# A change to a kernel

A Trainium2 kernel in raw Bass. Each change is traced through the code before it is run; then its result is given, and at the end why.

## The inputs

From the reference program:

~~~python
kernel_name = 'mk_flamingo_gated_d1_seqx_r8_be3f0d'
~~~

The reference program's inputs, by name, type and shape:

~~~text
x: float32 [128, 64, 128]
ctx_1024: float32 [128, 64, 128]
itok_BxS_8_8191: int32 [128, 64]
itok_BxS2_1_8191: int32 [128, 64]
mask_BxSxS2_if1: int32 [128, 64, 64]
g_xattn: float32 [1]
g_ffn: float32 [1]
L0_xattn_W_q: float32 [128, 128]
L0_xattn_W_k: float32 [128, 128]
L0_xattn_W_v: float32 [128, 128]
L0_xattn_W_o: float32 [128, 128]
L0_ffn_gamma: float32 [128]
L0_ffn_beta: float32 [128]
L0_ffn_w_q: float32 [2048, 128]
L0_ffn_keys: float32 [8, 32, 2, 128]
L0_ffn_key_in: float32 [1024, 128]
L0_ffn_key_out: float32 [1024, 128]
~~~

## The kernel

This version passes the check below. Parts that the changes do not touch are left out, as marked.

~~~python
import concourse.bass as bass
from concourse import mybir
from contextlib import ExitStack
import numpy as np
F32 = mybir.dt.float32
BF16 = mybir.dt.bfloat16
F16 = mybir.dt.float16
I32 = mybir.dt.int32
U16 = mybir.dt.uint16
ALU = mybir.AluOpType
ACT = mybir.ActivationFunctionType
AX = mybir.AxisListType
P = 128
B, S, D = 128, 64, 128
T = B * S // P
H, HD = 16, 8
HG = H // 4
HP = H // 2
FH, NK, K8 = 8, 32, 8
LO = NK * NK // P
QROWS, KROWS = 9, 6
ROWS = QROWS + KROWS
G4 = 4
PAIRS = [(a, b) for a in range(K8) for b in range(K8) if (a + 1) * (b + 1) <= K8]
NC = len(PAIRS)
BLOCKS = [(0, slice(0, 1), slice(0, 8)), (8, slice(1, 2), slice(0, 4)), (12, slice(2, 4), slice(0, 2)),
          (16, slice(4, 8), slice(0, 1))]
HALF = P // 2
Q32 = P // 4
MASKED = -1.0e30
EPS = 1e-5
W_SCALE = 2.0 ** 14
W2_SCALE = 2.0 ** 11
QK_SCALE = 2.0 ** 4
SCORE = QK_SCALE ** 2
SLOPES = [float(np.float32((2.0 ** (-8.0 / H)) ** i)) for i in range(1, H + 1)]
def bf16_parts(v):
    out, rest = [], np.asarray(v, np.float32)
    for _ in range(3):
        top = (rest.view(np.uint32) & np.uint32(0xFFFF0000)).view(np.float32)
        out.append(top)
        rest = rest - top
    return out
def shape_constants():
    s = bf16_parts(-np.asarray(SLOPES, np.float32) * np.float32(SCORE))
    slope_rows = np.stack([np.repeat(s[j], S) for _ in range(3) for j in range(3)])
    of_batch = np.zeros((KROWS, P), np.float32)
    of_batch[0:3, 0:S] = 1.0
    of_batch[3:6, S:P] = 1.0
    copy = (np.arange(P) // HD) % 4
    low = -np.stack([copy >= 2, copy % 2 == 1], 1).astype(np.float32)
    return np.ascontiguousarray(slope_rows, np.float32), of_batch, np.ascontiguousarray(low)
def wait(eng, sem, value):
    if not (isinstance(value, int) and value <= 0):
        eng.wait_ge(sem, value)
def steps(eng, body, n, lead=2, tail=2):
    for i in range(lead):
        body(i, i // 2, i % 2)
    with eng.Fori(lead // 2, (n - tail) // 2) as j:
        for par in range(2):
            body(2 * j + par, j, par)
    for i in range(n - tail, n):
        body(i, i // 2, i % 2)
class Chain:
    def __init__(self, eng, sem, start=0):
        self.eng, self.sem, self.base, self.n = eng, sem, start, 0
    def at(self, base):
        self.base, self.n = base, 0
    def add(self, ins):
        self.n += 1
        ins.then_inc(self.sem, 1)
    def settle(self, but=0):
        wait(self.eng, self.sem, self.base + self.n - but)
    def link(self, ins):
        self.add(ins)
        self.settle()
def rows(ap, count):
    s = list(ap.shape)
    return ap.unsqueeze(len(s)).broadcast_to(s + [count])
def gated_block(nc, x, ctx, qpos, kpos, mask, g_x, g_f, wq, wk, wv, wo, gamma, beta, w_ffn, keys,
# ... lines 81 to 85 left out
    krows_d = nc.dram_tensor("krows_d", (B, 3, H * S), BF16, kind="Internal").ap()
    qrows_d = nc.dram_tensor("qrows_d", (B, 3, 3, S), BF16, kind="Internal").ap()
# ... lines 88 to 90 left out
    with es:
        def sb(name, shape, dt=F32):
            return es.enter_context(nc.sbuf_tensor(name, shape, dt))[:]
        def sem(name):
            return es.enter_context(nc.semaphore(name))
        X = sb("X", [P, T, D])
        ZT = sb("ZT", [P, T * P])
# ... lines 98 to 110 left out
        A = sb("A", [P, 2, P, HALF], F16)
        WORDS = 24576
        AR = sb("AR", [P, WORDS])
# ... lines 114 to 145 left out
        E = carve([P, H, S])
        ET = carve([P, HP, P])
# ... lines 148 to 164 left out
        brow_b = zcarve([KROWS, P], BF16)
        carve, at = carver(AR, WORDS)
        iota = carve([P, P, HALF], F16)
        iotaL = carve([P, LO, P], F16)
# ... lines 169 to 171 left out
        w2 = carve([P, T // 2, P], F16)
        shared = at[0]
        zb = [carve([P, 4, D]) for _ in range(2)]
        xs = [carve([P, P]) for _ in range(2)]
        sim = [carve([P, 2, FH, NK]) for _ in range(2)]
        s8 = [carve([P, 2, FH, K8]) for _ in range(2)]
        i8 = carve([P, 2, G4 * FH, K8], U16)
        i8f = carve([P, 2, G4 * FH, K8], F16)
        cand = [carve([P, FH, NC]) for _ in range(2)]
        ccode = carve([P, G4 * FH, NC], F16)
        val = carve([P, G4 * FH, K8])
        pk = carve([P, G4 * FH, K8], U16)
        planes = carve([P, NC, G4 * FH, K8], F16)
        wgt = carve([P, G4 * FH, K8])
        wnorm = carve([P, G4 * FH, K8])
        wsum = carve([P, G4 * FH])
        codeT = carve([P, 2, P], U16)
        codeHL = carve([P, 2, 2, P], U16)
        wRest = carve([P, 2, P])
        wFull = carve([P, 2, P])
        carve, at = carver(AR, WORDS, shared)
        Bm = [carve([P, 2, 2, LO, P], F16) for _ in range(2)]
        oh = carve([P, 2, LO, P], F16)
        GG = [carve([P, LO, 2, P]) for _ in range(2)]
# ... lines 196 to 198 left out
        PS = es.enter_context(nc.psum_tensor("PS", [P, 8, 512], F32))[:]
        in_x, in_w, in_p, in_m = (sem("in_" + n) for n in "xwpm")
        ids, zeros, const_rows, prep = sem("ids"), sem("zeros"), sem("const_rows"), sem("prep")
        w_T, w_T_sb, w2_ps, w2_sb, gates_ok = (sem(n) for n in ("w_T", "w_T_sb", "w2_ps", "w2_sb", "gates_ok"))
        parts_ok, parts_out, std_in, std_out = (sem(n) for n in ("parts_ok", "parts_out", "std_in", "std_out"))
        ctx_in = [sem(f"ctx_in{n}") for n in range(2)]
        rows_in = [sem(f"rows_in{n}") for n in range(2)]
        xn_ready, in_T, in_T_sb = sem("xn_ready"), sem("in_T"), sem("in_T_sb")
        q_ps, k_ps, v_ps, q_hi, k_hi, q_sb, k_sb, v_sb = (
            sem(n) for n in ("q_ps", "k_ps", "v_ps", "q_hi", "k_hi", "q_sb", "k_sb", "v_sb"))
        mask_ok, shifted, probs = (sem(n) for n in ("mask_ok", "shifted", "probs"))
        e_T, e_T_sb, av_ok, attn_ok = (sem(n) for n in ("e_T", "e_T_sb", "av_ok", "attn_ok"))
        attn_T, attn_T_sb, wo_ok, x2_ok, stat_ok = (
            sem(n) for n in ("attn_T", "attn_T_sb", "wo_ok", "x2_ok", "stat_ok"))
        dve0, dve1, dve2 = (sem(f"dve{n}") for n in range(3))
        z_ok, z_T, z_sb, z_stat, bn_ok = (sem(n) for n in ("z_ok", "z_T", "z_sb", "z_stat", "bn_ok"))
        xs_ok, sim_ps, sim_sb = (sem(n) for n in ("xs_ok", "sim_ps", "sim_sb"))
        idx_ok, val_ok, ccode_ok, planes_ok, diff_ok, exp_ok, rsum_ok = (
            sem(n) for n in ("idx_ok", "val_ok", "ccode_ok", "planes_ok", "diff_ok", "exp_ok", "rsum_ok"))
        picks_ok, picks_T, picks_sb, split_ok, hl_ok, w_ok, rest_ok, oh_zero = (
            sem(n) for n in ("picks_ok", "picks_T", "picks_sb", "split_ok", "hl_ok", "w_ok", "rest_ok", "oh_zero"))
        iota_ok = sem("iota_ok")
        a_ok, p_ps, p2_sb, pt_ok, g_ok = (sem(n) for n in ("a_ok", "p_ps", "p2_sb", "pt_ok", "g_ok"))
        o_ps, gel_sb, f_ps, y_ok = (sem(n) for n in ("o_ps", "gel_sb", "f_ps", "y_ok"))
        row_tile, poolc = sem("row_tile"), sem("poolc")
        oh_ok, lo_hot = sem("oh_ok"), sem("lo_hot")
        y_out = [sem(f"y_out{n}") for n in range(2)]
        def placed(gi, part):
            two = PS[:, 2 * (gi % 2):2 * (gi % 2) + 2, :].rearrange("p b n -> p (b n)")
            return two.rearrange("p (t a c l) -> p l a c t", a=2, c=2, l=LO)[:, :, :, part, :]
        block = es.enter_context(nc.Block())
        XPIECE = 8
        @block.sync
        def _(sp):
            sp.dma_start(posI[:, 0, :], qpos).then_inc(in_p, 16)
            sp.dma_start(posI[:, 1, :], kpos).then_inc(in_p, 16)
            sp.dma_start(srow_f, slope_rows).then_inc(in_p, 16)
            sp.dma_start(brow_f, of_batch).then_inc(in_p, 16)
            sp.dma_start(low, low_rows).then_inc(in_p, 16)
            for n, w in enumerate((wq, wk, wv, wo)):
                sp.dma_start(wnat[:, n, :], w).then_inc(in_w, 16)
            sp.dma_start(gates[:, 0:1], g_x.unsqueeze(0).broadcast_to([P, 1])).then_inc(in_w, 16)
            sp.dma_start(gates[:, 1:2], g_f.unsqueeze(0).broadcast_to([P, 1])).then_inc(in_w, 16)
            sp.dma_start(bn[:, 0:1], gamma.unsqueeze(1)).then_inc(in_w, 16)
# ... lines 243 to 258 left out
            def load(i, j, par):
                wait(sp, in_T, i - 1)
                sp.dma_start(cb[par], ctx_t[i, :, :]).then_inc(ctx_in[par], 16)
                wait(sp, row_tile, 4 * i - 4)
                sp.dma_start(rrow[par][QROWS:ROWS, :], krows_t[i, :, :]).then_inc(rows_in[par], 16)
                sp.dma_start(lrow[par][0:QROWS, :].rearrange("r (c q) -> r c q", c=2), qrows_t[i, :, :, :]).then_inc(rows_in[par], 16)
            steps(sp, load, T)
            def store(p, j, par):
                wait(sp, y_ok, p + 1)
                sp.dma_start(out_t[:, bass.ds(2 * p, 2), :], yb[par]).then_inc(y_out[par], 16)
# ... lines 269 to 272 left out
        def _(pool):
# ... lines 274 to 287 left out
            pool.iota(iota, pattern=[[1, P], [0, HALF]], base=0, channel_multiplier=0,
                      allow_small_or_imprecise_dtypes=True).then_inc(iota_ok, 1)
            pool.iota(iotaL, pattern=[[1, LO], [0, P]], base=0, channel_multiplier=0,
                      allow_small_or_imprecise_dtypes=True).then_inc(iota_ok, 1)
            pool.memset(planes, 0.0).then_inc(iota_ok, 1)
            pool.wait_ge(iota_ok, 3)
            def weight_rest(g):
                wait(pool, picks_sb, g + 1)
                pool.nop(nofuse=True)
                pool.tensor_tensor(wRest, wFull, w1[:, bass.ds(2 * g, 2), :], ALU.subtract).then_inc(rest_ok, 1)
            def candidates(g, first=False):
                if not first:
                    weight_rest(g - 1)
                wait(pool, idx_ok, G4 * g + G4)
                pool.nop(nofuse=True)
                pool.tensor_scalar(i8f[:, 0], i8[:, 0], float(NK), 1.0, ALU.mult, ALU.mult).then_inc(poolc, 1)
                pool.tensor_copy(i8f[:, 1], i8[:, 1]).then_inc(poolc, 1)
                wait(pool, poolc, 2 * g + 2)
                wait(pool, planes_ok, g)
                for at, ra, rb in BLOCKS:
                    na, nb = ra.stop - ra.start, rb.stop - rb.start
                    last = pool.tensor_tensor(ccode[:, :, at:at + na * nb].rearrange("p t (a b) -> p t a b", a=na),
                                              rows(i8f[:, 0, :, ra], nb),
                                              i8f[:, 1, :, rb].unsqueeze(2).broadcast_to([P, G4 * FH, na, nb]), ALU.add)
                last.then_inc(ccode_ok, 1)
                wait(pool, val_ok, g + 1)
                wait(pool, picks_ok, g)
                pool.tensor_tensor(wgt, val, rows(val[:, :, 0], K8), ALU.subtract).then_inc(diff_ok, 1)
                wait(pool, rsum_ok, g + 1)
                wait(pool, picks_T, g)
                pool.tensor_tensor(wnorm, wgt, rows(wsum, K8), ALU.mult).then_inc(picks_ok, 1)
            candidates(0, first=True)
            candidates(1)
            with pool.Fori(2, T // G4) as g:
                candidates(g)
            weight_rest(T // G4 - 1)
            pool.wait_ge(picks_T, T // G4)
            pool.wait_ge(split_ok, T // G4)
            pool.wait_ge(hl_ok, T // G4)
            pool.wait_ge(w_ok, T // G4)
            pool.memset(oh, 0.0).then_inc(oh_zero, 1)
            def lo_hots(p, buf, q):
                wait(pool, oh_ok, p + 1)
                wait(pool, p_ps, 4 * p + 2 * q - 6)
                pool.nop(nofuse=True)
                toks = slice(HALF * q, HALF * q + HALF)
                for part, w in enumerate((w1, w2)):
                    last = pool.tensor_tensor(Bm[buf][:, :, part, :, toks], oh[:, :, :, toks],
                                              w[:, bass.ds(p, 1), toks].unsqueeze(1).broadcast_to([P, 2, LO, HALF]), ALU.mult)
                last.then_inc(lo_hot, 1)
            def weigh(p, par, gi):
                wait(pool, pt_ok, 4 * p + gi + 1)
                wait(pool, gel_sb, 4 * p + 4)
                g = GG[par][:, :, :, Q32 * gi:Q32 * gi + Q32]
                pool.tensor_tensor(g, g, Pt[gi % 2], ALU.mult).then_inc(g_ok, 1)
            lo_hots(0, 0, 0)
            lo_hots(0, 0, 1)
            def step(p, j, par):
                more = not (isinstance(p, int) and p == T // 2 - 1)
                weigh(p, par, 0)
                weigh(p, par, 1)
                if more:
                    lo_hots(p + 1, 1 - par, 0)
                weigh(p, par, 2)
                weigh(p, par, 3)
                if more:
                    lo_hots(p + 1, 1 - par, 1)
            steps(pool, step, T // 2)
        @block.scalar
        def _(act):
# ... lines 358 to 361 left out
            def inputs_out(i):
                wait(act, in_T, i + 1)
                wait(act, v_ps, i)
                act.activation(xT, PS[:, 0, 0:P], ACT.Copy)
                src = PS[:, 0, P:2 * P].rearrange("p (b k) -> p b k", b=2)
                act.activation(cT, src.unsqueeze(2).broadcast_to([P, 2, 2, S]), ACT.Copy).then_inc(in_T_sb, 1)
            def q_high(i):
                wait(act, q_ps, i + 1)
                wait(act, row_tile, 4 * i)
                act.activation(Qp.rearrange("p a b -> p (a b)"), PS[:, 1, :], ACT.Copy).then_inc(q_hi, 1)
            def k_high(i):
                wait(act, k_ps, i + 1)
                wait(act, row_tile, 4 * i)
                act.activation(Kp.rearrange("p a b -> p (a b)"), PS[:, 2, :], ACT.Copy).then_inc(k_hi, 1)
            def v_out(i, par):
                wait(act, v_ps, i + 1)
                wait(act, av_ok, i - 1)
                for h2 in range(2):
                    r = slice(64 * h2, 64 * h2 + 64)
                    src = PS[r, 0, 256:512].rearrange("p (b h a d) -> p b h a d", b=2, h=HP, a=2)
                    last = act.activation(Vb[par][r, :, :, h2, 0:HD], src[:, :, :, h2, :], ACT.Copy)
                last.then_inc(v_sb, 1)
# ... lines 384 to 391 left out
            def step(i, j, par):
                last = isinstance(i, int) and i == T - 1
                if not last:
                    q_high(i + 1)
                for n in range(2):
                    wait(act, shifted, 2 * i + n + 1)
                    act.activation(Ef[:, 512 * n:512 * n + 512], Ef[:, 512 * n:512 * n + 512], ACT.Exp,
                                   scale=1.0 / SCORE).then_inc(probs, 1)
                    if n == 0 and not last:
                        k_high(i + 1)
                if not last:
                    v_out(i + 1, 1 - par)
                if not (isinstance(i, int) and i < 2):
                    attn_out(i - 2)
                wait(act, av_ok, i)
                for n in range(2):
                    wait(act, e_T, 2 * i + n + 1)
                    act.activation(ETf[:, 512 * n:512 * n + 512], PS[:, 5 + n, :], ACT.Copy).then_inc(e_T_sb, 1)
                if not (isinstance(i, int) and i >= T - 2):
                    inputs_out(i + 2)
            def attn_out(i):
                wait(act, attn_T, i + 1)
                wait(act, wo_ok, i)
                act.activation(aT, PS[:, 1, 0:P], ACT.Copy).then_inc(attn_T_sb, 1)
# ... lines 416 to 420 left out
            def z_out(c, j, par):
                wait(act, z_T, c + 1)
                act.activation(ZT[:, bass.ds(c * 512, 512)], PS[:, par, :], ACT.Copy).then_inc(z_sb, 1)
# ... lines 424 to 428 left out
            def picks_out(g):
                wait(act, picks_T, g + 1)
                wait(act, split_ok, g)
                wait(act, rest_ok, g)
                act.activation(codeT.rearrange("p a b -> p (a b)"), PS[:, 2, 0:256], ACT.Copy)
                weights = PS[:, 2, 256:512].rearrange("p (a b) -> p a b", a=2)
                act.activation(w1[:, bass.ds(2 * g, 2), :], weights, ACT.Copy, scale=W_SCALE)
                act.activation(wFull, weights, ACT.Copy, scale=W_SCALE).then_inc(picks_sb, 1)
            def lists_out(g):
                wait(act, split_ok, g + 1)
                act.activation(hi16[:, bass.ds(2 * g, 2), :], codeHL[:, 0], ACT.Copy)
                act.activation(lo16[:, bass.ds(2 * g, 2), :], codeHL[:, 1], ACT.Copy).then_inc(hl_ok, 1)
                wait(act, rest_ok, g + 1)
                act.activation(w2[:, bass.ds(2 * g, 2), :], wRest, ACT.Copy, scale=W2_SCALE).then_inc(w_ok, 1)
            def normed(i, par):
                wait(act, sim_ps, i - 1)
                act.activation(xs[par], ZT[:, bass.ds(i * P, P)], ACT.Identity, bias=bn[:, 6:7],
                               scale=bn[:, 5:6]).then_inc(xs_ok, 1)
            normed(0, 0)
            def exponentials(g):
                wait(act, diff_ok, g + 1)
                act.activation(wgt, wgt, ACT.Exp).then_inc(exp_ok, 1)
            def select(g, first=False, last=False):
                for k in range(G4):
                    i = G4 * g + k
                    if not (last and k == G4 - 1):
                        normed(i + 1, (k + 1) % 2)
                    wait(act, sim_ps, i + 1)
                    wait(act, idx_ok, i - 1)
                    act.activation(sim[k % 2].rearrange("p a h k -> p (a h k)"), PS[:, k % 2, :], ACT.Copy).then_inc(sim_sb, 1)
                    if not first:
                        if k == 1:
                            exponentials(g - 1)
                        if k == 2:
                            picks_out(g - 1)
                        if k == 3:
                            lists_out(g - 1)
            select(0, first=True)
            select(1)
            with act.Fori(2, T // G4 - 1) as g:
                select(g)
            select(T // G4 - 1, last=True)
            exponentials(T // G4 - 1)
            picks_out(T // G4 - 1)
            lists_out(T // G4 - 1)
            def second_part(p, gi):
                n = 4 * p + gi
                wait(act, p_ps, n + 1)
                wait(act, pt_ok, n - 1)
                act.activation(p2[gi % 2], placed(gi, 1),
                               ACT.Copy, scale=1.0 / W2_SCALE).then_inc(p2_sb, 1)
            def gelu(p, par, k):
                m = 4 * p + k
                wait(act, o_ps, m + 1)
                wait(act, f_ps, p - 1)
                act.activation(GG[par][:, 2 * k:2 * k + 2].rearrange("p l h t -> p (l h t)"), PS[:, 4 + k % 2, :],
                               ACT.Gelu).then_inc(gel_sb, 1)
            for k in range(4):
                gelu(0, 0, k)
            second_part(0, 0)
            second_part(0, 1)
            def step2(p, j, par):
                second_part(p, 2)
                second_part(p, 3)
                if not (isinstance(p, int) and p == T // 2 - 1):
                    for k in range(4):
                        gelu(p + 1, 1 - par, k)
                    second_part(p + 1, 0)
                    second_part(p + 1, 1)
            steps(act, step2, T // 2)
        @block.tensor
        def _(pe):
# ... lines 501 to 512 left out
            for a in range(2):
                for h in range(FH):
                    c = (a * FH + h) * NK
                    last = pe.matmul(PS[:, 4, c:c + NK], wfn[:, a * FH + h, :],
                                     keyT[:, h // 4, a, (h % 4) * NK:(h % 4) * NK + NK], start=True, stop=True)
            last.then_inc(w2_ps, 1)
            pe.wait_ge(w2_sb, 1)
            pe.wait_ge(const_rows, 32)
            def inputs_T(i, j, par):
                wait(pe, xn_ready, i + 1)
                wait(pe, ctx_in[par], 16 * (j + 1))
                wait(pe, v_sb, i)
                pe.transpose(PS[:, 0, 0:P], xnb[par], idf)
                pe.transpose(PS[:, 0, P:2 * P], cb[par], idf).then_inc(in_T, 1)
            def project(i):
                wait(pe, in_T_sb, i + 1)
                wait(pe, attn_T_sb, i - 3)
                for g in range(HG):
                    last = pe.matmul(PS[:, 1, g * P:g * P + P], WqT[:, g].rearrange("p a b c -> p (a b c)"), xT,
                                     start=True, stop=True)
                last.then_inc(q_ps, 1)
                wait(pe, x2_ok, i - 3)
                for g in range(HG):
                    last = pe.matmul(PS[:, 2, g * P:g * P + P], WkT[:, g].rearrange("p a b c -> p (a b c)"), cT[:, :, 0, :],
                                     start=True, stop=True)
                last.then_inc(k_ps, 1)
                for b in range(2):
                    last = pe.matmul(PS[:, 0, 256 + b * P:256 + b * P + P],
                                     cT[:, b].rearrange("p c k -> p (c k)"), WvT,
                                     start=True, stop=True)
                last.then_inc(v_ps, 1)
            def scores(i, j, par):
# ... lines 545 to 549 left out
                for n in range(2):
                    o = PS[:, 3 + n, :]
                    pe.matmul(o, lrow[par], rrow[par][:, 512 * n:512 * n + 512], start=True, stop=False,
                              skip_group_check=True)
                    pe.matmul(o.rearrange("p (h k) -> p h k", k=S), idb, mb[par].unsqueeze(1).broadcast_to([P, 8, S]),
                              start=False, stop=False, skip_group_check=True)
                for k, r4 in enumerate((0, 2, 1, 3)):
# ... lines 557 to 559 left out
                    for g in range(HG):
                        c = (4 * (r4 % 2) + g) * S
                        for b in range(2):
                            last = pe.matmul(PS[64 * b:64 * b + 64, 3 + n, c:c + S],
                                             Qp[r, g, 64 * b:64 * b + 64], Kp[r, g, 64 * b:64 * b + 64],
                                             start=False, stop=(k >= 2 and g == HG - 1), skip_group_check=True)
                    last.then_inc(row_tile, 1)
            def probs_T(i):
                for n in range(2):
                    wait(pe, probs, 2 * i + n + 1)
                    wait(pe, e_T_sb, 2 * i + n - 1)
                    for c in range(4):
                        p = 4 * n + c
                        last = pe.transpose(PS[:, 5 + n, c * P:c * P + P],
                                            E[:, 2 * p:2 * p + 2, :].rearrange("p h k -> p (h k)"), idf)
                    last.then_inc(e_T, 1)
            def values(i, par):
                wait(pe, e_T_sb, 2 * i + 2)
                wait(pe, v_sb, i + 1)
                wait(pe, attn_ok, i)
                for p in range(HP):
                    for b in range(2):
                        last = pe.matmul(PS[64 * b:64 * b + 64, 7, 18 * p:18 * p + 18], ET[:, p, 64 * b:64 * b + 64],
                                         Vb[par][:, b, p].rearrange("p a d -> p (a d)"), start=True, stop=True)
                last.then_inc(av_ok, 1)
            def attn_turn(i):
                wait(pe, attn_ok, i + 1)
                wait(pe, attn_T_sb, i)
                wait(pe, q_sb, min(i + 4, T) if isinstance(i, int) else i + 4)
                pe.transpose(PS[:, 1, 0:P], attn.rearrange("p h d -> p (h d)"), idf).then_inc(attn_T, 1)
            def attn_wo(i):
                wait(pe, attn_T_sb, i + 1)
                wait(pe, x2_ok, i)
                wait(pe, k_sb, min(i + 4, T) if isinstance(i, int) else i + 4)
                pe.matmul(PS[:, 2, 0:P], aT, WoT, start=True, stop=True).then_inc(wo_ok, 1)
            inputs_T(0, 0, 0)
            project(0)
            inputs_T(1, 0, 1)
            def step(i, j, par):
                scores(i, j, par)
                if not (isinstance(i, int) and i == T - 1):
                    project(i + 1)
                if not (isinstance(i, int) and i == 0):
                    values(i - 1, 1 - par)
                if not (isinstance(i, int) and i < 2):
                    attn_turn(i - 2)
                probs_T(i)
                if not (isinstance(i, int) and i < 2):
                    attn_wo(i - 2)
                if not (isinstance(i, int) and i >= T - 2):
                    inputs_T(i + 2, j + 1, par)
            steps(pe, step, T, lead=4)
# ... lines 612 to 617 left out
            def z_turn(c, j, par):
                wait(pe, z_ok, c + 1)
                wait(pe, z_sb, c - 1)
                for k in range(4):
                    last = pe.transpose(PS[:, par, k * P:k * P + P], zb[par][:, k, :], idf)
                last.then_inc(z_T, 1)
            steps(pe, z_turn, T // 4)
            pe.wait_ge(z_sb, T // 4)
            pe.wait_ge(z_stat, T // 4)
            def picks_turn(g):
                wait(pe, picks_sb, g)
                wait(pe, planes_ok, g + 1)
                for q in range(2):
                    cols = slice(16 * q, 16 * q + 16)
                    for c in range(NC):
                        pe.matmul(PS[:, 2, q * P:q * P + P], planes[:, c, cols, :].rearrange("p a b -> p (a b)"), idh,
                                  start=(c == 0), stop=(c == NC - 1))
                wait(pe, picks_ok, g + 1)
                for q in range(2):
                    cols = slice(16 * q, 16 * q + 16)
                    last = pe.transpose(PS[:, 2, 256 + q * P:256 + q * P + P],
                                        wnorm[:, cols, :].rearrange("p a b -> p (a b)"), idf)
                last.then_inc(picks_T, 1)
            def sims(g, first=False):
                for k in range(G4):
                    i = G4 * g + k
                    wait(pe, xs_ok, i + 1)
                    wait(pe, sim_sb, i - 1)
                    pe.matmul(PS[:, k % 2, :], xs[k % 2], W2, start=True, stop=True).then_inc(sim_ps, 1)
                    if k == 2 and not first:
                        picks_turn(g - 1)
            sims(0, first=True)
            sims(1)
            with pe.Fori(2, T // G4) as g:
                sims(g)
            picks_turn(T // G4 - 1)
            pe.wait_ge(picks_sb, T // G4)
            def expert_in(p, par, k):
                m = 4 * p + k
                wait(pe, gel_sb, m - 1)
                for n in range(2):
                    last = pe.matmul(PS[:, 4 + k % 2, n * 256:n * 256 + 256], kinT[:, 2 * k + n, :],
                                     ZT[:, bass.ds(p * 256, 256)], start=True, stop=True)
                last.then_inc(o_ps, 1)
            def place(p, par, gi):
                q = gi // 2
                n = 4 * p + gi
                wait(pe, a_ok, 2 * p + q + 1)
                wait(pe, lo_hot, 2 * p + q + 1)
                wait(pe, pt_ok, n - 1)
                for t in range(Q32):
                    last = pe.matmul(PS[:, 2 * (gi % 2) + t // 16, 32 * (t % 16):32 * (t % 16) + 32],
                                     A[:, q, :, Q32 * (gi % 2) + t], Bm[par][:, :, :, :, Q32 * gi + t],
                                     start=True, stop=True)
                last.then_inc(p_ps, 1)
            def expert_out(p, par):
                wait(pe, g_ok, 4 * p + 4)
                wait(pe, y_ok, p)
                for half in range(2):
                    for l in range(LO):
                        last = pe.matmul(PS[:, 6, half * P:half * P + P], GG[par][:, l, half, :], kout[:, l, :],
                                         start=(l == 0), stop=(l == LO - 1))
                last.then_inc(f_ps, 1)
# ... lines 681 to 684 left out
            def step2(p, j, par):
                place(p, par, 2)
                place(p, par, 3)
                if not (isinstance(p, int) and p == 0):
                    expert_out(p - 1, 1 - par)
                if not (isinstance(p, int) and p == T // 2 - 1):
                    for k in range(4):
                        expert_in(p + 1, 1 - par, k)
                    place(p + 1, 1 - par, 0)
                    place(p + 1, 1 - par, 1)
# ... lines 695 to 697 left out
        def _(dve):
            ch = Chain(dve, dve0)
            def layernorm_scale(which, done):
# ... lines 701 to 703 left out
                ch.add(dve.tensor_tensor(lnt[:, 1, :], m2e, m2o, ALU.add))
                ch.settle()
                ch.add(dve.tensor_scalar(mean, mean, 0.5, None, ALU.mult))
                ch.add(dve.tensor_tensor(lnt[:, 0, :], lnt[:, 0, :], lnt[:, 0, :], ALU.mult))
                ch.add(dve.tensor_scalar(lnt[:, 1, :], lnt[:, 1, :], 1.0 / D, EPS, ALU.mult, ALU.add))
                ch.settle()
                dve.scalar_tensor_tensor(lnt[:, 1, :], lnt[:, 0, :], 0.25, lnt[:, 1, :], ALU.mult, ALU.add).then_inc(std_in, 1)
                dve.wait_ge(std_out, done)
                ch.link(dve.reciprocal(rstd, lnt[:, 2, :]))
            dve.wait_ge(in_p, 80)
            ch.link(dve.tensor_copy(posF, posI))
            for h in range(H):
                ch.add(dve.tensor_scalar(kbias[:, h, :], posF[:, 1, :], SLOPES[h] * SCORE, None, ALU.mult))
            for par in range(2):
                ch.add(dve.tensor_copy(rrow[par][0:QROWS, :], srow_f))
            ch.add(dve.tensor_copy(brow_b, brow_f))
            ch.settle()
            kf = kbias.rearrange("p h k -> p (h k)")
            for n in range(3):
                ch.add(dve.tensor_copy(kparts[:, n, :], kf))
                ch.add(dve.tensor_copy(qparts[:, n, :], posF[:, 0, :]))
                ch.settle()
                if n < 2:
                    ch.add(dve.tensor_tensor(kf, kf, kparts[:, n, :], ALU.subtract))
# ... lines 728 to 753 left out
            def normalise(i, par):
                wait(dve, in_T, i - 1)
                dve.tensor_scalar(xnb[par].unsqueeze(1), X[:, bass.ds(i, 1), :], mean[:, bass.ds(i, 1)], rstd[:, bass.ds(i, 1)],
                                  ALU.subtract, ALU.mult).then_inc(xn_ready, 1)
            def mask_term(i, par):
                wait(dve, row_tile, 4 * i - 4)
                dve.tensor_scalar(mb[par].unsqueeze(1), maskI[:, bass.ds(i, 1), :], 0.0, MASKED, ALU.is_equal,
                                  ALU.mult).then_inc(mask_ok, 1)
            def q_low(i):
                wait(dve, q_hi, i + 1)
                dve.scalar_tensor_tensor(Qp.rearrange("p a b -> p (a b)"), Qp.rearrange("p a b -> p (a b)"), low[:, 0:1],
                                         PS[:, 1, :], ALU.mult, ALU.add).then_inc(q_sb, 1)
            def k_low(i):
                wait(dve, k_hi, i + 1)
                dve.scalar_tensor_tensor(Kp.rearrange("p a b -> p (a b)"), Kp.rearrange("p a b -> p (a b)"), low[:, 1:2],
                                         PS[:, 2, :], ALU.mult, ALU.add).then_inc(k_sb, 1)
            def residual(i):
                wait(dve, wo_ok, i + 1)
                xi = X[:, bass.ds(i, 1), :]
                dve.scalar_tensor_tensor(xi, PS[:, 2, 0:P].unsqueeze(1), gates[:, 2:3], xi, ALU.mult,
                                         ALU.add).then_inc(x2_ok, 1)
                wait(dve, x2_ok, i + 1)
                dve.bn_stats(stats[:, bass.ds(i, 1), :], xi).then_inc(stat_ok, 1)
# ... lines 777 to 781 left out
            LINKS = 3
            link1 = Chain(dve, dve1)
            def step(i, j, par):
                link1.at(0 if isinstance(i, int) and i == 0 else LINKS * i - 2)
                wait(dve, row_tile, 4 * i + 4)
                s = PS[:, 3:5, :].rearrange("p b (h k) -> p (b h) k", k=S)
                link1.add(dve.tensor_reduce(smax, s, AX.X, ALU.max))
                if not (isinstance(i, int) and i == T - 1):
                    mask_term(i + 1, 1 - par)
                link1.settle()
                wait(dve, e_T, 2 * i)
                for n in range(2):
                    hs = slice(8 * n, 8 * n + 8)
                    dve.tensor_tensor(E[:, hs, :], s[:, hs, :], rows(smax[:, hs], S), ALU.subtract).then_inc(shifted, 1)
                if not (isinstance(i, int) and i == T - 1):
                    q_low(i + 1)
                    k_low(i + 1)
                if not (isinstance(i, int) and i >= T - 2):
                    normalise(i + 2, par)
                if not (isinstance(i, int) and i == 0):
                    attended(i - 1)
                    assert link1.n == LINKS
                if not (isinstance(i, int) and i < 2):
                    residual(i - 2)
            def attended(i):
                wait(dve, av_ok, i + 1)
                o = PS[:, 7, 0:144].rearrange("p (h e) -> p h e", e=HD + 1)
                link1.link(dve.tensor_scalar(den, o[:, :, HD], 1.0, None, ALU.add))
                link1.link(dve.reciprocal(den, den))
                wait(dve, attn_T, i)
                dve.tensor_tensor(attn, o[:, :, 0:HD], rows(den, HD), ALU.mult).then_inc(attn_ok, 1)
            steps(dve, step, T, lead=4)
            link1.at(LINKS * T - 2)
            attended(T - 1)
            residual(T - 2)
# ... lines 817 to 819 left out
            def normalise2(c, par):
                wait(dve, z_T, c - 1)
                for k in range(4):
                    i = 4 * c + k
                    last = dve.tensor_scalar(zb[par][:, k:k + 1, :], X[:, bass.ds(i, 1), :], mean[:, bass.ds(i, 1)],
                                             rstd[:, bass.ds(i, 1)], ALU.subtract, ALU.mult)
                last.then_inc(z_ok, 1)
            normalise2(0, 0)
            def step1b(c, j, par):
                if not (isinstance(c, int) and c == T // 4 - 1):
                    normalise2(c + 1, 1 - par)
                wait(dve, z_sb, c + 1)
                dve.bn_stats(stats[:, bass.ds(c, 1), :], ZT[:, bass.ds(c * 512, 512)]).then_inc(z_stat, 1)
            steps(dve, step1b, T // 4)
            dve.wait_ge(z_stat, T // 4)
            ch.link(dve.bn_aggr(bn[:, 2:4], stats[:, 0:T // 4, :].rearrange("p a b -> p (a b)")))
            dve.tensor_scalar(bn[:, 4:5], bn[:, 3:4], EPS, None, ALU.add).then_inc(std_in, 1)
            dve.wait_ge(std_out, 3)
            ch.link(dve.reciprocal(bn[:, 4:5], bn[:, 7:8]))
            ch.link(dve.tensor_tensor(bn[:, 5:6], bn[:, 4:5], bn[:, 0:1], ALU.mult))
            ch.link(dve.tensor_tensor(bn[:, 7:8], bn[:, 5:6], bn[:, 2:3], ALU.mult))
            dve.tensor_tensor(bn[:, 6:7], bn[:, 1:2], bn[:, 7:8], ALU.subtract).then_inc(bn_ok, 1)
            dve.wait_ge(iota_ok, 3)
            link2 = Chain(dve, dve2)
            def split(g):
                wait(dve, picks_sb, g + 1)
                wait(dve, hl_ok, g)
                dve.tensor_scalar(codeHL[:, 0], codeT, 3, None, ALU.logical_shift_right)
                dve.tensor_scalar(codeHL[:, 1], codeT, LO - 1, None, ALU.bitwise_and).then_inc(split_ok, 1)
            def pick(k):
                for h in range(FH):
                    last = dve.max_index(pk[:, k * FH + h, :], val[:, k * FH + h, :], cand[k % 2][:, h])
                link2.add(last)
            def decode(g):
                wait(dve, ccode_ok, g + 1)
                wait(dve, picks_T, g)
                link2.settle()
                for c, (a, b) in enumerate(PAIRS):
                    k0 = (a + 1) * (b + 1) - 1
                    last = dve.scalar_tensor_tensor(planes[:, c, :, k0:K8], pk[:, :, k0:K8], float(c),
                                                    rows(ccode[:, :, c], K8 - k0), ALU.is_equal, ALU.mult)
                last.then_inc(planes_ok, 1)
                wait(dve, exp_ok, g + 1)
                wait(dve, picks_ok, g)
                link2.add(dve.tensor_reduce(wsum, wgt, AX.X, ALU.add))
            def select(g, first=False):
                for k in range(G4):
                    i = G4 * g + k
                    par = k % 2
                    wait(dve, sim_sb, i + 1)
                    dve.nop(nofuse=True)
                    for a in range(2):
                        for h in range(FH):
                            last = dve.max(s8[par][:, a, h, :], sim[par][:, a, h, :])
                    link2.add(last)
                    if not (first and k == 0):
                        link2.settle(but=1)
                        dve.nop(nofuse=True)
                        pick((k - 1) % G4)
                        link2.settle(but=1)
                    else:
                        link2.settle()
                    for at, ra, rb in BLOCKS:
                        na, nb = ra.stop - ra.start, rb.stop - rb.start
                        last = dve.tensor_tensor(cand[par][:, :, at:at + na * nb].rearrange("p h (a b) -> p h a b", a=na),
                                                 rows(s8[par][:, 0, :, ra], nb),
                                                 s8[par][:, 1, :, rb].unsqueeze(2).broadcast_to([P, FH, na, nb]), ALU.add)
                    link2.add(last)
                    if k == 0:
                        wait(dve, ccode_ok, g)
                        dve.nop(nofuse=True)
                    for a in range(2):
                        for h in range(FH):
                            last = dve.max_index(i8[:, a, k * FH + h, :], s8[par][:, a, h, :], sim[par][:, a, h, :])
                    last.then_inc(idx_ok, 1)
                    if k == 0 and not first:
                        decode(g - 1)
                    link2.settle()
                    if k == 0:
                        wait(dve, diff_ok, g)
                    dve.nop(nofuse=True)
                    for h in range(FH):
                        last = dve.max(val[:, k * FH + h, :], cand[par][:, h])
                    link2.add(last)
                    if k == G4 - 1:
                        link2.settle()
                        dve.sem_inc(val_ok, 1)
                    if k == 0 and not first:
                        dve.reciprocal(wsum, wsum).then_inc(rsum_ok, 1)
                    if k == 2 and not first:
                        split(g - 1)
            EACH = 4 * G4 + 1
            link2.at(0)
            select(0, first=True)
            assert link2.n == EACH - 2, link2.n
            link2.at(EACH - 2)
            select(1)
            with dve.Fori(2, T // G4) as g:
                link2.at(g * EACH - 2)
                select(g)
                assert link2.n == EACH, link2.n
            link2.at(EACH * (T // G4) - 2)
            link2.settle()
            pick(G4 - 1)
            decode(T // G4 - 1)
            link2.settle()
            dve.reciprocal(wsum, wsum).then_inc(rsum_ok, 1)
            split(T // G4 - 1)
            dve.wait_ge(hl_ok, T // G4)
            dve.wait_ge(oh_zero, 1)
            def hi_hots(p, q):
                wait(dve, p_ps, 4 * p + 2 * q - 2)
                src = hi16[:, bass.ds(p, 1), HALF * q:HALF * q + HALF]
                for n in range(2):
                    v = slice(64 * n, 64 * n + 64)
                    last = dve.tensor_tensor(A[:, q, v, :], src.broadcast_to([P, 64, HALF]), iota[:, v, :], ALU.is_equal)
                last.then_inc(a_ok, 1)
            def joined(p, gi):
                n = 4 * p + gi
                wait(dve, p2_sb, n + 1)
                wait(dve, g_ok, n - 1)
                dve.tensor_tensor(Pt[gi % 2], placed(gi, 0), p2[gi % 2], ALU.add).then_inc(pt_ok, 1)
            def finish(p, j, par):
                wait(dve, f_ps, p + 1)
                wait(dve, y_out[par], 16 * j)
                dve.scalar_tensor_tensor(yb[par], PS[:, 6, 0:256].rearrange("p (a d) -> p a d", a=2), gates[:, 3:4],
                                         X[:, bass.ds(2 * p, 2), :], ALU.mult, ALU.add).then_inc(y_ok, 1)
            def lo_ones(p):
                wait(dve, lo_hot, 2 * p)
                for half in range(2):
                    r = slice(64 * half, 64 * half + 64)
                    last = dve.tensor_tensor(oh[r, half], lo16[r, bass.ds(p, 1), :].broadcast_to([64, LO, P]), iotaL[r],
                                             ALU.is_equal)
                last.then_inc(oh_ok, 1)
            lo_ones(0)
            hi_hots(0, 0)
            hi_hots(0, 1)
            def step2(p, j, par):
                more = not (isinstance(p, int) and p == T // 2 - 1)
                joined(p, 0)
                joined(p, 1)
# ... lines 961 to 964 left out
                joined(p, 3)
                if not (isinstance(p, int) and p == 0):
                    finish(p - 1, j if par else j - 1, 1 - par)
                if more:
                    hi_hots(p + 1, 1)
            steps(dve, step2, T // 2, lead=4)
            finish(T // 2 - 1, T // 4 - 1, 1)
_INS = ["x", "ctx_1024", "itok_BxS_8_8191", "itok_BxS2_1_8191", "mask_BxSxS2_if1", "g_xattn", "g_ffn", "L0_xattn_W_q",
        "L0_xattn_W_k", "L0_xattn_W_v", "L0_xattn_W_o", "L0_ffn_gamma", "L0_ffn_beta", "L0_ffn_w_q", "L0_ffn_keys",
        "L0_ffn_key_in", "L0_ffn_key_out"]
def kernel(**inputs):
    import concourse.bacc as bacc
    from concourse.bass_utils import run_bass_kernel_spmd
    nc = bacc.Bacc("TRN2", target_bir_lowering=False, num_devices=1)
    arrays, args = {}, []
    given = [(n, inputs[n]) for n in _INS] + list(zip(("slope_rows", "of_batch", "low_rows"), shape_constants()))
    for name, a in given:
        a = np.ascontiguousarray(a)
        arrays[f"in_{name}"] = a
        args.append(nc.dram_tensor(f"in_{name}", a.shape, mybir.dt.from_np(a.dtype), kind="ExternalInput").ap())
    args.append(nc.dram_tensor("out_0", (B, S, D), F32, kind="ExternalOutput").ap())
# ... lines 986 to 989 left out
~~~

## The check

Each version is built for the chip and then run in the instruction-level simulator with its race detector on. The run must end, and the outputs must be finite and agree with the reference within bounds. A version can fail by a data race, a semaphore race, a deadlock, NaN or inf, wrong values, a read of memory that it has not written, or a refusal by the build. The simulator fills memory that was never written with NaN and refuses most reads of bytes that still belong to an earlier tile.

## Change 1, to the kernel above

~~~diff
--- before.py
+++ after.py
@@ -218,6 +218,7 @@
         picks_ok, picks_T, picks_sb, split_ok, hl_ok, w_ok, rest_ok, oh_zero = (
             sem(n) for n in ("picks_ok", "picks_T", "picks_sb", "split_ok", "hl_ok", "w_ok", "rest_ok", "oh_zero"))
         iota_ok = sem("iota_ok")
+        picked, picks_hot = sem("picked"), sem("picks_hot")
         a_ok, p_ps, p2_sb, pt_ok, g_ok = (sem(n) for n in ("a_ok", "p_ps", "p2_sb", "pt_ok", "g_ok"))
         o_ps, gel_sb, f_ps, y_ok = (sem(n) for n in ("o_ps", "gel_sb", "f_ps", "y_ok"))
         row_tile, poolc = sem("row_tile"), sem("poolc")
@@ -313,6 +314,19 @@
                 wait(pool, val_ok, g + 1)
                 wait(pool, picks_ok, g)
                 pool.tensor_tensor(wgt, val, rows(val[:, :, 0], K8), ALU.subtract).then_inc(diff_ok, 1)
+                wait(pool, picked, g + 1)
+                wait(pool, picks_T, g)
+                pool.nop(nofuse=True)
+                for c, (a, b) in enumerate(PAIRS):
+                    k0 = (a + 1) * (b + 1) - 1
+                    last = pool.tensor_scalar(planes[:, c, :, k0:K8], pk[:, :, k0:K8], float(c), 1.0, ALU.is_equal, ALU.mult)
+                last.then_inc(picks_hot, 1)
+                wait(pool, picks_hot, g + 1)
+                for c, (a, b) in enumerate(PAIRS):
+                    k0 = (a + 1) * (b + 1) - 1
+                    last = pool.tensor_tensor(planes[:, c, :, k0:K8], planes[:, c, :, k0:K8],
+                                              rows(ccode[:, :, c], K8 - k0), ALU.mult)
+                last.then_inc(planes_ok, 1)
                 wait(pool, rsum_ok, g + 1)
                 wait(pool, picks_T, g)
                 pool.tensor_tensor(wnorm, wgt, rows(wsum, K8), ALU.mult).then_inc(picks_ok, 1)
@@ -448,7 +462,7 @@
             def exponentials(g):
                 wait(act, diff_ok, g + 1)
                 act.activation(wgt, wgt, ACT.Exp).then_inc(exp_ok, 1)
-            def select(g, first=False, last=False):
+            def select(g, first=False, second=False, last=False):
                 for k in range(G4):
                     i = G4 * g + k
                     if not (last and k == G4 - 1):
@@ -459,16 +473,17 @@
                     if not first:
                         if k == 1:
                             exponentials(g - 1)
-                        if k == 2:
+                            if not second:
+                                lists_out(g - 2)
+                        if k == 3:
                             picks_out(g - 1)
-                        if k == 3:
-                            lists_out(g - 1)
             select(0, first=True)
-            select(1)
+            select(1, second=True)
             with act.Fori(2, T // G4 - 1) as g:
                 select(g)
             select(T // G4 - 1, last=True)
             exponentials(T // G4 - 1)
+            lists_out(T // G4 - 2)
             picks_out(T // G4 - 1)
             lists_out(T // G4 - 1)
             def second_part(p, gi):
@@ -644,7 +659,7 @@
                     wait(pe, xs_ok, i + 1)
                     wait(pe, sim_sb, i - 1)
                     pe.matmul(PS[:, k % 2, :], xs[k % 2], W2, start=True, stop=True).then_inc(sim_ps, 1)
-                    if k == 2 and not first:
+                    if k == 3 and not first:
                         picks_turn(g - 1)
             sims(0, first=True)
             sims(1)
@@ -849,16 +864,11 @@
             def pick(k):
                 for h in range(FH):
                     last = dve.max_index(pk[:, k * FH + h, :], val[:, k * FH + h, :], cand[k % 2][:, h])
-                link2.add(last)
-            def decode(g):
-                wait(dve, ccode_ok, g + 1)
-                wait(dve, picks_T, g)
-                link2.settle()
-                for c, (a, b) in enumerate(PAIRS):
-                    k0 = (a + 1) * (b + 1) - 1
-                    last = dve.scalar_tensor_tensor(planes[:, c, :, k0:K8], pk[:, :, k0:K8], float(c),
-                                                    rows(ccode[:, :, c], K8 - k0), ALU.is_equal, ALU.mult)
-                last.then_inc(planes_ok, 1)
+                if k == G4 - 1:
+                    last.then_inc(picked, 1)
+                else:
+                    link2.add(last)
+            def weight_sums(g):
                 wait(dve, exp_ok, g + 1)
                 wait(dve, picks_ok, g)
                 link2.add(dve.tensor_reduce(wsum, wgt, AX.X, ALU.add))
@@ -874,9 +884,11 @@
                     link2.add(last)
                     if not (first and k == 0):
                         link2.settle(but=1)
+                        if k == 1:
+                            wait(dve, picks_hot, g)
                         dve.nop(nofuse=True)
                         pick((k - 1) % G4)
-                        link2.settle(but=1)
+                        link2.settle(but=0 if k == 0 else 1)
                     else:
                         link2.settle()
                     for at, ra, rb in BLOCKS:
@@ -893,7 +905,7 @@
                             last = dve.max_index(i8[:, a, k * FH + h, :], s8[par][:, a, h, :], sim[par][:, a, h, :])
                     last.then_inc(idx_ok, 1)
                     if k == 0 and not first:
-                        decode(g - 1)
+                        weight_sums(g - 1)
                     link2.settle()
                     if k == 0:
                         wait(dve, diff_ok, g)
@@ -906,26 +918,27 @@
                         dve.sem_inc(val_ok, 1)
                     if k == 0 and not first:
                         dve.reciprocal(wsum, wsum).then_inc(rsum_ok, 1)
-                    if k == 2 and not first:
+                    if k == 3 and not first:
                         split(g - 1)
-            EACH = 4 * G4 + 1
+            EACH = 4 * G4
             link2.at(0)
             select(0, first=True)
-            assert link2.n == EACH - 2, link2.n
-            link2.at(EACH - 2)
+            assert link2.n == EACH - 1, link2.n
+            link2.at(EACH - 1)
             select(1)
             with dve.Fori(2, T // G4) as g:
-                link2.at(g * EACH - 2)
+                link2.at(g * EACH - 1)
                 select(g)
                 assert link2.n == EACH, link2.n
-            link2.at(EACH * (T // G4) - 2)
+            link2.at(EACH * (T // G4) - 1)
             link2.settle()
             pick(G4 - 1)
-            decode(T // G4 - 1)
+            weight_sums(T // G4 - 1)
             link2.settle()
             dve.reciprocal(wsum, wsum).then_inc(rsum_ok, 1)
             split(T // G4 - 1)
             dve.wait_ge(hl_ok, T // G4)
+            dve.wait_ge(picked, T // G4)
             dve.wait_ge(oh_zero, 1)
             def hi_hots(p, q):
                 wait(dve, p_ps, 4 * p + 2 * q - 2)
~~~

### Trace

1. The hunks, in order.
 - New semaphores `picked`, `picks_hot`.
 - Pool `candidates`: after the `wgt` difference it waits for `picked` and `picks_T`, builds one-hots of `pk` in `planes`, increments `picks_hot`, waits for it, multiplies by `ccode`, and increments `planes_ok`.
 - ACT `select`: flag `second`; `lists_out(g-2)` at k=1, `picks_out(g-1)` at k=3; the tail gains `lists_out(14)`.
 - PE `sims`: `picks_turn(g-1)` moves from k=2 to k=3.
 - DVE: `pick(3)` increments `picked` instead of `dve2`; `decode` shrinks to `weight_sums`; a `picks_hot` wait at k=1; `but=0` at k=0; `split` at k=3; `EACH` becomes 16; a final `picked` wait.

2. Link counts. T=64, so there are 16 groups. `select(0)`: k=0 adds max, cand, val (3); k=1..3 add max, pick, cand, val (12). The total is 15 = `EACH - 1`. For g>=1, k=0 adds max, cand, wsum, val (4) plus 12, giving 16 = `EACH`. Bases are 15 at g=1, 31 at g=2, 239 at g=15 and 255 at the end. Both asserts hold and the bases agree with the increments.

3. k=0 of group g, with base b. After max the count is b+1. `settle(but=1)` waits for b, the val max of k=3 that `pick(3)` reads. `pick(3)` adds nothing, so `settle(but=0)` waits for b+1, the `s8` max that the cand sums read. With `but=1` retained, that read would have been unguarded; the hunk covers it. At k=1 the pick adds again, and `but=1` waits for the max.

4. Does the uncounted `pick(3)` leave `cand[1]` open when k=1 rewrites it? The cand increment of k=0 comes from a later DVE instruction, and `link2.settle()` waits for it before the val max. VectorE's queue is strict FIFO, and the kernel's many `last.then_inc` groups already use a later same-engine increment to cover the earlier ones. The pick is therefore behind a met wait before `cand[1]` changes. Its read of val columns 24:32 is likewise past before k=3 rewrites them.

5. `pk` handover. Pool reads `pk` after `wait(pool, picked, g + 1)`. Picks 0 and 1 were settled during their own or following trips, and pick 2 by the `settle()` before k=3's val max, all before `pick(3)` issues. The next `pk` write is `pick(0)` at k=1 of the next group, after `wait(dve, picks_hot, g)`. For g=1 this means 1, raised by the last one-hot of candidates(0). Both directions close. For g=0 the value is 0 and no wait is needed, since nothing has read `pk`.

6. `planes`. The first writes follow the memset, covered by `pool.wait_ge(iota_ok, 3)`. At g, `wait(pool, picks_T, g)` says `picks_turn(g-1)` has read them. The multiply reads the one-hots after `wait(pool, picks_hot, g + 1)`. PE reads after `planes_ok` g+1. Columns below k0 stay zero, as before.

7. `ccode` is now written and read by Pool, and Pool never waits for `ccode_ok`. Is the read stale? `picked` does not cover it, because DVE raises `picked` before its own `ccode_ok` wait. The Trainium skill's GPSIMD page warns that consecutive Pool instructions are no barrier between cores. However, each core takes instructions in turn, and an instruction completes only when all eight are done, so completion of the last one-hot implies completion of the ccode sums before it. The `picks_hot` wait sits between those sums and the multiply. Reads and writes also stay in the same partitions. The reverse direction closes too: ccode of g+1 is written after `wait(pool, planes_ok, g)` with g advanced, thus after the multiply.

8. Operands and values. Pool `tensor_scalar` with a U16 input, an F16 output and immediates already appears for `i8f`; here it has `is_equal` with 1.0 as the second factor. All operands are in SBUF, so Pool's lack of PSUM access does not bite. The Trainium skill does not say that Pool lacks `is_equal`. (pk==c)*1*ccode equals the old (pk==c)*ccode; codes up to 1023 are exact in fp16, and `ccode` is finite, so 0*ccode is 0. Shapes: [P,32,8-k0] on both sides, matching `rows(ccode[:, :, c], K8 - k0)`.

9. Deadlock, group g (take 2). Pool in candidates(1) needs `picked` 2, from DVE select(2) k=0 before any wait other than `sim_sb` 9 and links. It then needs `picks_T` 1, from PE sims(1) k=3, which needs `planes_ok` 1 and `picks_ok` 1 from candidates(0). DVE at k=0 waits `ccode_ok` 2, `exp_ok` 2 and `diff_ok` 2; Pool raises ccode and diff before the `picked` wait, and ACT raises exp at k=1 once sim copy 9 is done, needing `idx_ok` 8. `rsum_ok` 2 follows at the end of k=0. `picks_hot` 2 at DVE k=1 needs only steps already met.

10. k=3 of group 2. PE issues sim matmul 11, then `picks_turn(1)`, needing `picks_sb` 1, `planes_ok` 2, `picks_ok` 2. ACT copies sim 11, then `picks_out(1)` needs `picks_T` 2, `split_ok` 1 and `rest_ok` 1, from select(1) k=3 and the head of candidates(1). DVE raises `idx_ok` 12 and `val_ok` 3 before `split(1)` waits for `picks_sb` 2 and `hl_ok` 1. The latter comes from `lists_out(0)` at ACT select(2) k=1. No cycle forms.

11. First and last trips. select(1, second=True) skips `lists_out(-1)` and select(2) begins with `lists_out(0)`. On ACT the last group does `lists_out(13)`, `picks_out(14)`; the tail does exponentials(15), `lists_out(14)`, `picks_out(15)`, `lists_out(15)`. `split(14)` runs at DVE select(15) k=3 and `weight_rest(14)` at the head of candidates(15), so waits of 15 are met. DVE's tail gives `picked` 16, then sums and `split(15)` with `hl_ok` 15. Each list is written exactly once.

12. `wRest` has no semaphore of its own against ACT's read. `weight_rest(g)` waits `picks_sb` g+1, raised by `picks_out(g)`, and ACT issues `lists_out(g-1)` before it in both loop and tail. FIFO order on ACT keeps it closed. `codeT` is guarded by `split_ok`, `codeHL` by `hl_ok`, `wFull` by `rest_ok`. PSUM bank 2 alternates PE and ACT through `picks_T` and `picks_sb`.

13. `wsum` and `wgt` after the removed waits. The reduce waits `exp_ok` and the `picks_ok` of the previous wnorm; the settle precedes the reciprocal. DVE's dropped waits on `ccode_ok` g+1 and `picks_T` served only planes and ccode, which DVE no longer touches.

14. Reused space: `Bm`, `oh`, `GG` overlay these buffers. Pool's `oh` memset follows `picks_T` 16, which implies `planes_ok` 16 and PE's reads. `Bm` follows `oh_ok`, after all DVE picks, and Pool's own `pk` and `ccode` reads lie behind `planes_ok` and hence `picks_T`. `GG` follows `o_ps`, after PE's `picks_sb` 16. The carvers are partly left out, but no size changes.

15. Semaphores: `picked` is incremented only by DVE and `picks_hot` only by Pool, once a group in order, and never cleared. Every wait has one source.

16. Nothing found fails. The riskiest new access is Pool's read of `ccode` in the multiply, closed by `wait(pool, picks_hot, g + 1)`; next is the pk rewrite, closed by `wait(dve, picks_hot, g)`. The small remaining doubt is the builder's view of the comparison on Pool. The forecast is a pass.

Verdict before the run: it passes the check (chance of passing: 88 in 100).

### Result

The version passed the check.

## Why change 1 passed

A near version failed with a data race:

~~~text
RaceCondition: Single-core race (core 0)
READ(AR) without proper synchronization with prior op WRITE(AR) which is DVE instruction #4367, but this READ is only synchronized with DVE instructions through #4356.
Prior Instruction I-4969 : DVE TensorReduce wait:S[picks_ok]>=15 out=[dt.float32@AR_set+19968:[[24576, 128], [1, 32]]] in=[dt.float32@AR_set+19456:[[24576, 128], [8, 32], [1, 8]]] op=AluOpType.add axis=AxisListType.X  update:S[dve2]++1
Current Instruction I-4971 : DVE Reciprocal wait:S[dve2]>=255 out=[dt.float32@AR_set+19968:[[24576, 128], [1, 32]]] in=[dt.float32@AR_set+19968:[[24576, 128], [1, 32]]]  update:S[rsum_ok]++1
~~~

From that version to this one:

~~~diff
--- before.py
+++ after.py
@@ -931,5 +931,5 @@
                 select(g)
                 assert link2.n == EACH, link2.n
-            link2.at(EACH * (T // G4) - 2)
+            link2.at(EACH * (T // G4) - 1)
             link2.settle()
             pick(G4 - 1)
~~~

The change moves `pick(G4 - 1)` off `dve2` by giving it `picked`, so each group after group 0 adds one link fewer to `dve2`, and the bases from g=2 on shift (0 and the 15 at g=1 keep their values). Group 0 adds 15 and each later group 16, so after 16 groups the count is 255. The tail line `link2.at(EACH * (T // G4) - 1)` gives 255. `pick(G4 - 1)` adds no link, the wsum reduce adds one, and `link2.settle()` therefore waits for 256 before `dve.reciprocal(wsum, wsum)`.

The near version keeps `- 2` there. Its base is 254, so the same settle waits for 255, which the last group's val max has already supplied. The message shows exactly this: Reciprocal with `wait:S[dve2]>=255`, reading words at `AR_set+19968` that the TensorReduce wrote, whose own update makes 256. No assert stands after the tail, so the wrong base builds silently.

The rule behind the message: a DVE read of an earlier DVE write needs a wait that covers that write, or an explicit drain between them. The Trainium skill's VectorE page agrees that the DRAIN after every DVE op does not make such a read safe.

Of the other new handovers, Pool's read of `pk` holds by `wait(pool, picked, g + 1)`, the `pk` rewrite by `wait(dve, picks_hot, g)`, and the multiply's reads of `planes` and `ccode` by `wait(pool, picks_hot, g + 1)`.

The trace in hindsight. The forecast was right. Step 2 decided it: "239 at g=15 and 255 at the end" recounts correctly, and step 13's "the settle precedes the reciprocal" names the pair the near version breaks. Neither step spelled out the resulting wait of 256, and step 16 ranked the Pool `ccode` read as riskiest instead of the tail count. Step 14 rested partly on the left-out carvers. The pass settles the doubt in steps 8 and 16 for the build and simulator: `is_equal` on Pool with these operands is accepted. It also bears out the lack of a cycle in steps 9 and 10. Behaviour on a chip was not run.

To carry over. When an instruction is moved off a counted semaphore in a kernel with hand-set bases, recount every base, above all a tail base with no assert after it, and compare the final wait with the increment of the write it must cover.
